# A change to a kernel

A Trainium2 kernel in raw Bass. Each change is traced through the code before it is run; then its result is given, and at the end why.

## The inputs

From the reference program:

~~~python
kernel_name = 'mk_seq_postln_d1_jaxref_r8_1211c7'
~~~

The reference program's inputs, by name, type and shape:

~~~text
L0_attn_hidden_states: float32 [2, 1024, 256]
L0_attn_Wqkv: float32 [8192, 256]
L0_attn_Wz: float32 [4096, 256]
L0_attn_Wb: float32 [32, 256]
L0_attn_Wa: float32 [32, 256]
L0_attn_conv_w: float32 [8192, 4]
L0_attn_dt_bias: float32 [32]
L0_attn_A_log: float32 [32]
L0_attn_norm_w: float32 [128]
L0_attn_Wout: float32 [256, 4096]
L0_ffn_weight: float32 [256, 256]
L0_ffn_scale_weight: float32 [256]
L0_ffn_bias: float32 [256]
~~~

## The kernel

This version passes the check below.

~~~python
from contextlib import ExitStack
import numpy as np
import concourse.bass as bass
from concourse import mybir
from concourse.alu_op_type import AluOpType as ALU
F32 = mybir.dt.float32
ACT = mybir.ActivationFunctionType
P = 128
HID = 256
KT = HID // P
NB = 2
NV = 2
U = NB * NV
KH = 16
NVH = KH * NV
SEQ = 1024
NC = SEQ // P
ITEMS = KH * NC
AHEAD = 3
TAPS = 4
WIN = P + TAPS - 1
NX = NC + AHEAD
RING = 4
BLK = 16
NBLK = P // BLK
LANES = NBLK * U
TILES = 6
WCOLS = TILES * KT * P
WSLOT = WCOLS + 4 * TAPS
NSC = 5
L2_EPS = 1e-6
RMS_EPS = 1e-6
LN_EPS = 1e-5
C_ID, C_LE, C_GT, C_ONE, C_OFF, C_LOW, C_END = (
    0, P, 2 * P, 3 * P, 4 * P, 5 * P, 5 * P + BLK * BLK)
def build(nc, xwin, xtok, wall, wab, dtb, alog, normw, wout, fw, fscale, fbias, const, out):
    ctx = ExitStack()
    with ctx:
        def sb(name, shape, dt=F32):
            return ctx.enter_context(nc.sbuf_tensor(name, shape, dt))
        def sem(name):
            return ctx.enter_context(nc.semaphore(name))
        xw = sb("xw", [P, NX, KT, NB, WIN])
        wh = sb("wh", [P, WSLOT])
        wo = sb("wo", [P, KH + 1, NV, HID])
        cst = sb("cst", [P, C_END])
        sc = sb("sc", [P, ITEMS + AHEAD, NSC, U])
        acc = sb("acc", [P, NC, NB, HID])
        nw = sb("nw", [P, 1])
        state = sb("state", [P, NB, NV, P])
        ident, le, gt = cst[:, C_ID:C_ID + P], cst[:, C_LE:C_LE + P], cst[:, C_GT:C_GT + P]
        ones, off = cst[:, C_ONE:C_ONE + P], cst[:, C_OFF:C_OFF + P]
        kq = sb("kq", [P, RING, NB, 2, P])
        zs = sb("zs", [P, RING, U, P])
        vt = sb("vt", [P, RING, U, P])
        kd = sb("kd", [P, RING, U, P])
        mp = sb("mp", [P, RING, U, 2, P])
        si = sb("si", [P, RING, NSC, U])
        tq = sb("tq", [P, RING, 4])
        moff = sb("moff", [P, 2, U, P])
        tu = sb("tu", [P, 2, 2, U, P])
        ufin = sb("ufin", [P, U, P])
        early = mp[:].rearrange("p r u n i -> p (r u n i)")
        tt, ta, tb, la, ea, eb = (early[:, 512 * n:512 * (n + 1)].rearrange("p (m h) -> p m h", h=NVH) for n in range(6))
        gall = early[:, 3072:3584].rearrange("p (m u) -> p m u", u=U)
        nega = early[:, 3584:3584 + NVH]
        rows = sb("rows", [P, 2 * NVH])
        wabs = sb("wabs", [P, KT, 2 * NVH])
        ckq = sb("ckq", [P, NB, 2, P])
        cv = sb("cv", [P, NB, NV, P])
        vch = sb("vch", [P, NB, NV, P])
        gle = sb("gle", [P, U, P])
        dec = sb("dec", [P, U, P])
        junk = sb("junk", [P, 8, P])
        ss = sb("ss", [P, 4])
        rec = sb("rec", [P, 4])
        bp = sb("bp", [P, U])
        wk = sb("wk", [P, U])
        nk = sb("nk", [P, NB])
        half = sb("half", [P, U])
        mhalf = sb("mhalf", [P, U])
        n1, n1t, n2 = (sb(n, [P, U, P]) for n in ("n1", "n1t", "n2"))
        v1, v2 = sb("v1", [P, U, P]), sb("v2", [P, U, P])
        lanes = sb("lanes", [LANES, BLK, BLK])
        tl = sb("tl", [LANES, 2, BLK, BLK])
        step_ = BLK * P + BLK
        m_flat = nc.dram_tensor("m_rows", (U * NBLK * step_,), F32).ap()
        m_rows = m_flat.rearrange("(u x) -> u x", u=U)[:, 0:P * P].rearrange("u (r i) -> r u i", i=P)
        m_diagonal = m_flat.rearrange("(l x) -> l x", x=step_)[:, 0:BLK * P].rearrange(
            "l (a i) -> l a i", a=BLK)[:, :, 0:BLK]
        from_lanes = nc.dram_tensor("from_lanes", (NBLK, 2, U, BLK, BLK), F32).ap()
        prod = sb("prod", [LANES, BLK * BLK])
        dl = sb("dl", [P, U, P])
        ys = sb("ys", [P, U, P])
        os_ = sb("os", [P, U, P])
        og = sb("og", [P, U, P])
        eq = sb("eq", [P, NB])
        sso, var, rstd = sb("sso", [P, U]), sb("var", [P, U]), sb("rstd", [P, U])
        ps = [ctx.enter_context(nc.psum_tensor(f"bank{i}", [P, 512], F32)) for i in range(8)]
        def bank(g, a=None, b=None):
            v = ps[g % 8][:]
            if a is None:
                return v
            return v[:, 0:a * b].rearrange("p (a b) -> p a b", a=a)
        in_x, in_w, in_c, in_wo = sem("in_x"), sem("in_w"), sem("in_c"), sem("in_wo")
        in_acc, lanes_in, lanes_via, blocks_out, blocks_via, outs = (
            sem(n) for n in "in_acc lanes_in lanes_via blocks_out blocks_via outs".split())
        (p_k, p_q, p_v0, p_v1, p_z, p_ks, p_qs, p_n, p_nt, p_n2, p_v1m, p_v2m, p_v3m, p_v4m, p_y, p_py,
         p_up, p_qkt, p_vt, p_d, p_kk, p_ot, p_wo) = (sem("pe_" + n) for n in (
            "k q v0 v1 z ks qs n nt n2 inv1 inv2 inv3 inv4 y py up qkt vt d kk ot wo").split())
        a_tap, a_thz, a_thkq, a_thv, a_n, a_nt, a_n2, a_o1, a_y, a_ss, a_sso, a_dec = (
            sem("act_" + n) for n in "tap thz thkq thv n nt n2 o1 y ss sso dec".split())
        (d_cvk, d_cvq, d_cv0, d_cv1, d_kq, d_v, d_z, d_dl, d_nt, d_v1, d_v2, d_v3, d_u, d_o, d_s, d_tq, d_rec, d_bp,
         d_wk, d_kd, d_vt, d_mp, d_var, d_on, d_og, d_acc, d_eq, d_si) = (sem("dve_" + n) for n in (
            "cvk cvq cv0 cv1 kq v z dl nt v1 v2 v3 u o s tq rec bp wk kd vt mp var on og acc eq si").split())
        d_tap = [sem(f"dve_tap_{n}") for n in ("k", "q", "v0", "v1")]
        g_le, g_off, g_pm, g_blk, g_nk, g_rstd, g_step = (
            sem("pool_" + n) for n in "le off p blk nk rstd step".split())
        pre, pre_a, pre_d, pre_p = sem("pre"), sem("pre_act"), sem("pre_dve"), sem("pre_pe")
        def wait(eng, s, value):
            if isinstance(value, int) and value <= 0:
                return
            eng.wait_ge(s, value)
        def bc(ap, at, n):
            v = ap.unsqueeze(at)
            shape = list(v.shape)
            shape[at] = n
            return v.broadcast_to(shape)
        def by_batch(ap):
            return ap.rearrange("p (b v) -> p b v", b=NB)
        def slots(eng, body):
            for t in range(-AHEAD, 0):
                body(t, t % RING, t + AHEAD, None)
            with eng.Fori(0, KH) as kh:
                with eng.Fori(0, NC // RING) as lap:
                    for r in range(RING):
                        body(kh * NC + lap * RING + r, r, lap * RING + r + AHEAD, (kh, lap))
        over = xw[:].rearrange("p a b c d -> p (a b c d)")
        wfo = sb("wfo", [P, KT, HID])
        wfi = sb("wfi", [P, KT, HID])
        fsc = sb("fsc", [P, KT])
        brow = sb("brow", [P, HID])
        yt = [kq[:, n].rearrange("p b n i -> p (b n) i") for n in range(RING)]
        stats = sb("stats", [P, NC * NB, 6])
        mv = sb("mv", [P, NC * NB, 2])
        lrs = sb("lrs", [P, NC * NB])
        nhalf = sb("nhalf", [P, NC * NB])
        f_in, f_w, f_wt, f_wc, f_b, f_h, f_st, f_mv, f_eps, f_rs, f_y, f_t, f_tc, f_o = (
            sem("last_" + n) for n in "in w wt wc b h st mv eps rs y t tc o".split())
        block = ctx.enter_context(nc.Block())
        @block.sync
        def _(sp):
            sp.dma_start(xw[:], xwin).then_inc(in_x, 16)
            sp.dma_start(cst[:], const).then_inc(in_c, 16)
            sp.dma_start(wabs[:], wab).then_inc(in_c, 16)
            sp.dma_start(rows[:, 0:NVH], dtb.broadcast_to([P, NVH])).then_inc(in_c, 16)
            sp.dma_start(rows[:, NVH:2 * NVH], alog.broadcast_to([P, NVH])).then_inc(in_c, 16)
            sp.dma_start(nw[:], normw).then_inc(in_c, 16)
            sp.dma_start(wh[:], wall[0]).then_inc(in_w, 16)
            sp.dma_start(wo[:], wout).then_inc(in_wo, 16)
            sp.dma_start(wfo[:], fw).then_inc(f_in, 16)
            sp.dma_start(fsc[:], fscale).then_inc(f_in, 16)
            sp.dma_start(brow[:], fbias.broadcast_to([P, HID])).then_inc(f_in, 16)
            sp.dma_start(acc[:, 1:NC], xtok[:, 0:NC - 1]).then_inc(in_acc, 16)
            sp.dma_start(acc[:, 0], xtok[:, NC - 1]).then_inc(in_acc, 16)
            registers = []
            count_step = (4, 16, 1, 16 * NBLK, 16, 32, 1)
            def count_at(t):
                mb = t + 2
                return (4 * (mb + 1), 16 * mb, mb, 16 * NBLK * (mb - 1), 16 * (mb + 1), 32 * mb, t + 1)
            def body(t, r, cx, loop):
                steady = not isinstance(t, int)
                mb, rb, rt = t + 2, (r + 2) % RING, (r + 1) % 2
                if not steady:
                    counts = count_at(t)
                (mt_m, lanes_m, solved_m, placed_m, lanes_via_m, via_m, read_m) = registers if steady else counts
                back = steady or mb > 0
                if steady or mb >= 0:
                    wait(sp, d_mp, mt_m)
                    wait(sp, lanes_in, lanes_m)
                    sp.dma_start(m_rows, mp[:, rb, :, 0, :]).then_inc(lanes_via, 16)
                if back:
                    wait(sp, g_blk, solved_m)
                    wait(sp, blocks_out, placed_m)
                    for h in range(2):
                        sp.dma_start(from_lanes[:, h].rearrange("p u a b -> u p (a b)"),
                                     tl[:, h].rearrange("l a b -> l (a b)")).then_inc(blocks_via, 16)
                if steady or mb >= 0:
                    sp.wait_ge(lanes_via, lanes_via_m)
                    sp.dma_start(lanes[:], m_diagonal).then_inc(lanes_in, 16)
                if back:
                    sp.wait_ge(blocks_via, via_m)
                    wait(sp, d_acc, read_m)
                    for p in range(NBLK):
                        sp.dma_start(tu[BLK * p:BLK * (p + 1), rt, :, :, BLK * p:BLK * (p + 1)],
                                     from_lanes[p].rearrange("h u a b -> a (h u) b")).then_inc(blocks_out, 16)
                if steady:
                    for c, up in zip(registers, count_step):
                        sp.reg_add(c, c, up)
                elif t == -1:
                    for first_ in count_at(0):
                        registers.append(sp.alloc_register(f"count{len(registers)}"))
                        sp.reg_mov(registers[-1], first_)
            slots(sp, body)
            sp.wait_ge(lanes_in, 16 * (ITEMS + AHEAD - 1))
            sp.wait_ge(blocks_out, 16 * NBLK * (ITEMS + AHEAD - 2))
            for c in range(NC):
                sp.wait_ge(f_y, NC + c + 1)
                sp.dma_start(out[c], acc[:, (c + 1) % NC]).then_inc(outs, 16)
            sp.wait_ge(outs, 16 * NC)
        @block.tensor
        def _(pe):
            pe.wait_ge(in_x, 16)
            pe.wait_ge(in_c, 16 * 5)
            for cb in range(NC * NB):
                c, b = divmod(cb, NB)
                for k in range(KT):
                    last = nc.tensor.matmul(
                        ps[cb // 8][:, (cb % 8) * 64:(cb % 8 + 1) * 64], xw[:, c, k, b, TAPS - 1:WIN],
                        wabs[:, k, :], start=k == 0, stop=k == KT - 1)
            last.then_inc(pre_p, 1)
            pe.wait_ge(pre_d, 14)
            for n, tri in enumerate((le, gt, ones)):
                last = nc.tensor.matmul(ps[2 + n][:], tri, gall.rearrange("p a b -> p (a b)"), start=True, stop=True)
            last.then_inc(pre_p, 1)
            def body(t, r, cx, loop):
                steady = not isinstance(t, int)
                m1, m2, m3 = t + AHEAD, t + 1, t
                r1, r3 = (r + AHEAD) % RING, r
                e2 = (r + 1) % 2
                do2, do3 = steady or t + 1 >= 0, steady
                w = wh[:, 0:WCOLS].rearrange("p (n k c) -> p n k c", n=TILES, k=KT)
                def units(g, done, left, right):
                    for u in range(U):
                        last = nc.tensor.matmul(bank(g, U, P)[:, u], left(u), right(u), start=True, stop=True)
                    last.then_inc(done, 1)
                def project(g, n, done):
                    for k in range(KT):
                        last = nc.tensor.matmul(bank(g, NB, WIN), w[:, n, k, :], xw[:, cx, k, :, :],
                                                start=k == 0, stop=k == KT - 1)
                    last.then_inc(done, 1)
                def times_state(g, n, done):
                    for b in range(NB):
                        last = nc.tensor.matmul(bank(g, NB, 2 * P)[:, b], kq[:, r3, b, n, :],
                                                state[:, b].rearrange("p v d -> p (v d)"), start=True, stop=True)
                    last.then_inc(done, 1)
                if not steady:
                    wait(pe, a_dec, m1)
                if do3:
                    pe.wait_ge(a_nt, m3 + 1)
                    units(0, p_v1m, lambda u: n1[:, u], lambda u: tu[:, r3 % 2, 1, u])
                if steady and r == 1:
                    pe.wait_ge(in_w, loop[0] * 16 + loop[1] * 16 + 16)
                elif not steady and t == -AHEAD:
                    pe.wait_ge(in_w, 16)
                    pe.wait_ge(pre_a, 7)
                    pe.wait_ge(pre, 1)
                wait(pe, d_vt, m1)
                project(2, 0, p_k)
                wait(pe, d_mp, 4 * m1)
                project(4, 1, p_q)
                if do3:
                    pe.wait_ge(d_kd, m1)
                    pe.wait_ge(a_n2, m3 + 1)
                    pe.wait_ge(d_v1, m3 + 1)
                    units(1, p_v2m, lambda u: n2[:, u], lambda u: v1[:, u])
                    pe.wait_ge(d_on, m3 + 1)
                    times_state(5, 0, p_ks)
                    to_channels(m3)
                    pe.wait_ge(a_dec, m1)
                    pe.wait_ge(d_v2, m3 + 1)
                    units(3, p_v3m, lambda u: n2[:, u], lambda u: v2[:, u])
                    times_state(7, 1, p_qs)
                wait(pe, d_v2, m3 + 1)
                project(9, 2, p_v0)
                if do3:
                    pe.wait_ge(d_acc, m3 + 1)
                    pe.wait_ge(d_v3, m3 + 1)
                    units(6, p_v4m, lambda u: n2[:, u], lambda u: v2[:, u])
                pe.wait_ge(d_cvk, m1 + 1)
                project(10, 3, p_v1)
                pe.wait_ge(d_cvq, m1 + 1)
                zb = bank(12, U, P).rearrange("p (b v) i -> p v b i", b=NB)
                for v in range(NV):
                    for k in range(KT):
                        last = nc.tensor.matmul(zb[:, v], w[:, 4 + v, k, :], xw[:, cx, k, :, TAPS - 1:WIN],
                                                start=k == 0, stop=k == KT - 1)
                last.then_inc(p_z, 1)
                if do3:
                    pe.wait_ge(d_dl, 4 * (m3 + 1))
                    pe.wait_ge(d_u, m3 + 1)
                    units(11, p_y, lambda u: ufin[:, u], lambda u: dl[:, u])
                if do2:
                    pe.wait_ge(blocks_out, 16 * NBLK * (m2 + 1))
                    pe.wait_ge(g_off, m2 + 1)
                    units(13, p_n, lambda u: moff[:, e2, u], lambda u: tu[:, e2, 0, u])
                if do3:
                    pe.wait_ge(a_y, m3 + 1)
                    pe.wait_ge(g_pm, m3 + 1)
                    units(14, p_py, lambda u: mp[:, r3, u, 1, :], lambda u: ys[:, u])
                    pe.wait_ge(a_o1, 4 * (m3 + 1))
                    units(15, p_up, lambda u: kd[:, r3, u], lambda u: ys[:, u])
                if do2:
                    wait(pe, d_og, m3 + 1)
                    pe.wait_ge(a_n, m2 + 1)
                    for u in range(U):
                        last = nc.tensor.transpose(bank(16, U, P)[:, u], n1[:, u], ident)
                    last.then_inc(p_nt, 1)
                pe.wait_ge(d_cv0, m1 + 1)
                pe.wait_ge(d_kq, m1 + 1)
                for n in range(2 * NB):
                    last = nc.tensor.transpose(bank(17, 4, P)[:, n], kq[:, r1, n % NB, n // NB, :], ident)
                last.then_inc(p_qkt, 1)
                pe.wait_ge(d_v, m1 + 1)
                for u in range(U):
                    last = nc.tensor.transpose(bank(18, U, P)[:, u], vch[:, u // NV, u % NV, :], ident)
                last.then_inc(p_vt, 1)
                pe.wait_ge(g_le, m1 + 1)
                nc.tensor.matmul(bank(19), gt, gle[:].rearrange("p u i -> p (u i)"), start=True, stop=True).then_inc(p_d, 1)
                pe.wait_ge(d_z, m1 + 1)
                for b in range(NB):
                    last = nc.tensor.matmul(bank(20, NB, 2 * P)[:, b], kq[:, r1, b, 0, :],
                                            kq[:, r1, b].rearrange("p n i -> p (n i)"), start=True, stop=True)
                last.then_inc(p_kk, 1)
                if do2:
                    pe.wait_ge(a_n, m2 + 1)
                    pe.wait_ge(a_nt, m2 + 1)
                    units(21, p_n2, lambda u: n1t[:, u], lambda u: n1[:, u])
                if do3:
                    pe.wait_ge(d_o, m3 + 1)
                    out_project(m3, loop[0] + (1 if r else loop[1]))
            def to_channels(m):
                pe.wait_ge(d_on, m + 1)
                for u in range(U):
                    last = nc.tensor.transpose(bank(8, U, P)[:, u], os_[:, u], ident)
                last.then_inc(p_ot, 1)
            def out_project(m, head):
                pe.wait_ge(d_og, m + 1)
                for b in range(NB):
                    for v in range(NV):
                        last = nc.tensor.matmul(bank(22, NB, HID)[:, b], og[:, NV * b + v], wo[:, head, v, :],
                                                start=v == 0, stop=v == NV - 1)
                last.then_inc(p_wo, 1)
            pe.wait_ge(in_wo, 16)
            slots(pe, body)
            to_channels(ITEMS)
            pe.wait_ge(d_o, ITEMS)
            out_project(ITEMS, KH)
            pe.wait_ge(f_w, KT)
            pe.wait_ge(d_mp, 4 * (ITEMS + AHEAD))
            for k in range(KT):
                for o in range(KT):
                    last = nc.tensor.transpose(bank(4, 4, P)[:, KT * k + o], wfo[:, o, k * P:(k + 1) * P], ident)
            last.then_inc(f_wt, 1)
            def rows_to_channels(c):
                pe.wait_ge(f_y, c + 1)
                wait(pe, f_tc, c - 1)
                for b in range(NB):
                    for k in range(KT):
                        last = nc.tensor.transpose(bank(c % 2, 4, P)[:, KT * b + k],
                                                   acc[:, (c + 1) % NC, b, k * P:(k + 1) * P], ident)
                last.then_inc(f_t, 1)
            rows_to_channels(0)
            for c in range(NC):
                if c < NC - 1:
                    rows_to_channels(c + 1)
                pe.wait_ge(f_tc, c + 1)
                pe.wait_ge(f_wc, 1)
                wait(pe, f_h, c - 1)
                for b in range(NB):
                    for k in range(KT):
                        last = nc.tensor.matmul(bank(2 + c % 2, NB, HID)[:, b], yt[c % 2][:, KT * b + k], wfi[:, k],
                                                start=k == 0, stop=k == KT - 1)
                last.then_inc(f_o, 1)
        @block.scalar
        def _(act):
            act.wait_ge(pre_d, 3)
            nc.scalar.activation(ea, ta, ACT.Exp, scale=-1.0).then_inc(pre_a, 1)
            act.wait_ge(pre_a, 1)
            nc.scalar.activation(la, ea, ACT.Ln, bias=1.0).then_inc(pre_a, 1)
            nc.scalar.activation(eb, tb, ACT.Exp, scale=-1.0).then_inc(pre_a, 1)
            nc.scalar.activation(nega, rows[:, NVH:2 * NVH], ACT.Exp).then_inc(pre_a, 1)
            act.wait_ge(pre_p, 2)
            for n in range(3):
                nc.scalar.activation(sc[:, 0:ITEMS, 2 + n, :], ps[2 + n][:].rearrange("p (m u) -> p m u", u=U),
                                     ACT.Exp).then_inc(pre_a, 1)
            def body(t, r, cx, loop):
                steady = not isinstance(t, int)
                m1, m2, m3 = t + AHEAD, t + 1, t
                r1, r3 = (r + AHEAD) % RING, r
                do2, do3 = steady or t + 1 >= 0, steady
                taps = wh[:, WCOLS:WSLOT]
                def tap0(n, dst, g, s, before):
                    act.wait_ge(s, m1 + 1)
                    wait(act, before, m1)
                    nc.scalar.activation(dst, bank(g, NB, WIN)[:, :, 0:P], ACT.Copy,
                                         scale=taps[:, TAPS * n:TAPS * n + 1]).then_inc(a_tap, 1)
                def copy(dst, g, s, done, m, scale=1.0):
                    act.wait_ge(s, m + 1)
                    nc.scalar.activation(dst[:], bank(g, U, P), ACT.Copy, scale=scale).then_inc(done, 1)
                tap0(0, ckq[:, :, 0, :], 2, p_k, d_kq)
                tap0(1, ckq[:, :, 1, :], 4, p_q, d_kq)
                tap0(2, cv[:, :, 0, :], 9, p_v0, d_v)
                if do3:
                    act.wait_ge(p_ot, m3 + 1)
                    for u in range(U):
                        nc.scalar.activation(os_[:, u], bank(7, U, P)[:, u], ACT.Copy,
                                             scale=si[:, r3, 2, u:u + 1]).then_inc(a_o1, 1)
                tap0(3, cv[:, :, 1, :], 10, p_v1, d_v)
                act.wait_ge(d_cvk, m1 + 1)
                act.wait_ge(d_cvq, m1 + 1)
                nc.scalar.activation(kq[:, r1], ckq[:], ACT.Tanh, scale=0.5).then_inc(a_thkq, 1)
                if do3:
                    act.wait_ge(d_og, m3 + 1)
                act.wait_ge(p_z, m1 + 1)
                nc.scalar.activation(zs[:, r1], bank(12, U, P), ACT.Tanh, scale=0.5).then_inc(a_thz, 1)
                if do3:
                    copy(ys, 11, p_y, a_y, m3, -1.0)
                act.wait_ge(d_cv0, m1 + 1)
                act.wait_ge(d_cv1, m1 + 1)
                nc.scalar.activation(vch[:], cv[:], ACT.Tanh, scale=0.5).then_inc(a_thv, 1)
                if steady and r == 0:
                    with act.If(loop[1] > 0):
                        act.dma_start(wh[:], wall[loop[0] + 1]).then_inc(in_w, 16)
                if do2:
                    copy(n1, 13, p_n, a_n, m2)
                if do3:
                    act.wait_ge(d_o, m3 + 1)
                    for u in range(U):
                        nc.scalar.activation(junk[:, 4 + u], os_[:, u], ACT.Square,
                                             accum_out=sso[:, u:u + 1]).then_inc(a_sso, 1)
                if do2:
                    copy(n1t, 16, p_nt, a_nt, m2)
                act.wait_ge(p_qkt, m1 + 1)
                wait(act, d_tq, m1)
                for n in range(2 * NB):
                    nc.scalar.activation(junk[:, n], bank(17, 4, P)[:, n], ACT.Square,
                                         accum_out=ss[:, n:n + 1]).then_inc(a_ss, 1)
                act.wait_ge(p_d, m1 + 1)
                wait(act, d_mp, 4 * m1)
                nc.scalar.activation(dec[:], bank(19, U, P), ACT.Exp).then_inc(a_dec, 1)
                if do2:
                    copy(n2, 21, p_n2, a_n2, m2)
            slots(act, body)
            act.wait_ge(f_wt, 1)
            nc.scalar.activation(wfi[:].rearrange("p k o -> p (k o)"), bank(4), ACT.Copy).then_inc(f_wc, 1)
            for c in range(NC):
                act.wait_ge(f_t, c + 1)
                wait(act, f_o, c - 1)
                nc.scalar.activation(yt[c % 2], bank(c % 2, 4, P), ACT.Copy).then_inc(f_tc, 1)
        @block.vector
        def _(dve):
            nc.vector.memset(state[:], 0.0)
            nc.vector.memset(zs[:, RING - 1], 0.0).then_inc(d_acc, 1)
            nc.vector.memset(os_[:], 0.0).then_inc(d_on, 1)
            nc.vector.memset(tu[:], 0.0)
            nc.vector.memset(half[:], 0.5)
            nc.vector.memset(mhalf[:], -0.5)
            nc.vector.memset(sc[:, ITEMS:], 0.0).then_inc(pre, 1)
            dve.wait_ge(in_c, 16 * 5)
            dve.wait_ge(pre_p, 1)
            n_pre = [0]
            def step(ins):
                n_pre[0] += 1
                ins.then_inc(pre_d, 1)
            for h in range(2):
                ab = ps[h][:].rearrange("p (m n) -> p m n", m=8)
                nc.vector.tensor_tensor(tt[:, 8 * h:8 * h + 8], ab[:, :, NVH:2 * NVH], bc(rows[:, 0:NVH], 1, 8), ALU.add)
                last = nc.vector.tensor_copy(tb[:, 8 * h:8 * h + 8], ab[:, :, 0:NVH])
            step(last)
            dve.wait_ge(pre_d, 1)
            step(nc.vector.tensor_scalar(ta, tt, -1.0, None, ALU.mult))
            dve.wait_ge(pre_d, 2)
            step(nc.vector.tensor_tensor(ta, ta, tt, ALU.max))
            dve.wait_ge(pre_a, 4)
            step(nc.vector.tensor_scalar(eb, eb, 1.0, None, ALU.add))
            dve.wait_ge(pre_d, 4)
            step(nc.vector.reciprocal(eb, eb[:]))
            step(nc.vector.tensor_scalar(tt, tt, 0.0, None, ALU.max))
            dve.wait_ge(pre_d, 6)
            step(nc.vector.tensor_tensor(tt, tt, la, ALU.add))
            dve.wait_ge(pre_d, 7)
            dve.wait_ge(pre_a, 4)
            step(nc.vector.scalar_tensor_tensor(tt, tt, -1.0, bc(nega, 1, NC * NB), ALU.mult, ALU.mult))
            dve.wait_ge(pre_d, 8)
            for b in range(NB):
                src_g = tt.rearrange("p (c b) (k v) -> p b k c v", b=NB, v=NV)[:, b]
                src_b = eb.rearrange("p (c b) (k v) -> p b k c v", b=NB, v=NV)[:, b]
                by_item = lambda ap: ap.rearrange("p (k c) v -> p k c v", k=KH)
                step(nc.vector.tensor_copy(by_item(gall[:, :, NV * b:NV * b + NV]), src_g))
                step(nc.vector.tensor_copy(by_item(sc[:, 0:ITEMS, 0, NV * b:NV * b + NV]), src_g))
                step(nc.vector.tensor_copy(by_item(sc[:, 0:ITEMS, 1, NV * b:NV * b + NV]), src_b))
            dve.wait_ge(pre_a, 7)
            first = sc[:, 0:ITEMS].rearrange("p (k c) n u -> p c k n u", c=NC)[:, 0]
            for n in (2, 4):
                step(nc.vector.memset(first[:, :, n, :], 0.0))
            def body(t, r, cx, loop):
                steady = not isinstance(t, int)
                m1, m2, m3 = t + AHEAD, t + 1, t
                r1, r3 = (r + AHEAD) % RING, r
                e2 = (r + 1) % 2
                do2, do3 = steady or t + 1 >= 0, steady
                taps = wh[:, WCOLS:WSLOT]
                tiles = ((ckq[:, :, 0, :], 2, d_cvk), (ckq[:, :, 1, :], 4, d_cvq),
                         (cv[:, :, 0, :], 9, d_cv0), (cv[:, :, 1, :], 10, d_cv1))
                def conv(*steps):
                    for n, i in steps:
                        dst, g, done = tiles[n]
                        if i == 1:
                            dve.wait_ge(a_tap, 4 * m1 + n + 1)
                        else:
                            dve.wait_ge(d_tap[n], 2 * m1 + i - 1)
                        nc.vector.scalar_tensor_tensor(
                            dst, bank(g, NB, WIN)[:, :, i:i + P], taps[:, TAPS * n + i:TAPS * n + i + 1], dst,
                            ALU.mult, ALU.add).then_inc(d_tap[n] if i < TAPS - 1 else done, 1)
                def silu2(dst, x, tanh_done, done):
                    dve.wait_ge(tanh_done, m1 + 1)
                    nc.vector.scalar_tensor_tensor(dst, dst, 1.0, x, ALU.add, ALU.mult).then_inc(done, 1)
                flat = lambda ap: ap.rearrange("p a b i -> p (a b i)")
                if not steady and t == -AHEAD:
                    dve.wait_ge(pre, 1)
                    dve.wait_ge(pre_d, 16)
                nc.vector.tensor_scalar(si[:, r1], sc[:, m1], 1.0, None, ALU.mult).then_inc(d_si, 1)
                if do3:
                    dve.wait_ge(p_v1m, m3 + 1)
                    nc.vector.tensor_tensor(v1[:], tu[:, r3 % 2, 1], bank(0, U, P), ALU.subtract).then_inc(d_v1, 1)
                conv((0, 1), (0, 2))
                if do3:
                    dve.wait_ge(p_v2m, m3 + 1)
                    dve.wait_ge(d_v1, m3 + 1)
                    nc.vector.tensor_tensor(v2[:], v1[:], bank(1, U, P), ALU.add).then_inc(d_v2, 1)
                conv((0, 3), (1, 1), (1, 2), (1, 3))
                if do3:
                    dve.wait_ge(p_v3m, m3 + 1)
                    nc.vector.tensor_tensor(v2[:], v1[:], bank(3, U, P), ALU.add).then_inc(d_v3, 1)
                    dve.wait_ge(p_ks, m3 + 1)
                    for u in range(U):
                        nc.vector.scalar_tensor_tensor(dl[:, u], bank(5, U, P)[:, u], si[:, r3, 2, u:u + 1],
                                                       vt[:, r3, u], ALU.mult, ALU.subtract).then_inc(d_dl, 1)
                    gate(m3, (r + RING - 1) % RING)
                    dve.wait_ge(p_v4m, m3 + 1)
                    nc.vector.tensor_tensor(ufin[:], v1[:], bank(6, U, P), ALU.add).then_inc(d_u, 1)
                conv((2, 1), (2, 2), (3, 1), (2, 3), (3, 2), (3, 3))
                silu2(flat(kq[:, r1]), flat(ckq[:]), a_thkq, d_kq)
                silu2(zs[:, r1], bank(12, U, P), a_thz, d_z)
                wait(dve, p_vt, m1)
                silu2(flat(vch[:]), flat(cv[:]), a_thv, d_v)
                if do3:
                    dve.wait_ge(p_py, m3 + 1)
                    dve.wait_ge(a_o1, 4 * (m3 + 1))
                    nc.vector.tensor_tensor(os_[:], os_[:], bank(14, U, P), ALU.add).then_inc(d_o, 1)
                    dve.wait_ge(p_up, m3 + 1)
                    for u in range(U):
                        s_u = state[:, u // NV, u % NV]
                        nc.vector.scalar_tensor_tensor(s_u, s_u, si[:, r3, 4, u:u + 1], bank(15, U, P)[:, u],
                                                       ALU.mult, ALU.add).then_inc(d_s, 1)
                    nc.vector.tensor_scalar(eq[:], tq[:, r3, NB:2 * NB], 4 * RMS_EPS * 4 * P, None, ALU.mult).then_inc(d_eq, 1)
                    dve.wait_ge(d_eq, m3 + 1)
                    dve.wait_ge(a_sso, 4 * (m3 + 1))
                    nc.vector.scalar_tensor_tensor(by_batch(var[:]), by_batch(sso[:]), 4.0 / P, bc(eq[:], 2, NV),
                                                   ALU.mult, ALU.add).then_inc(d_var, 1)
                dve.wait_ge(a_ss, 4 * (m1 + 1))
                nc.vector.tensor_scalar(tq[:, r1], ss[:], 0.25, L2_EPS, ALU.mult, ALU.add).then_inc(d_tq, 1)
                dve.wait_ge(d_tq, m1 + 1)
                nc.vector.reciprocal(rec[:], tq[:, r1]).then_inc(d_rec, 1)
                dve.wait_ge(d_rec, m1 + 1)
                dve.wait_ge(d_si, m1 + 1)
                nc.vector.scalar_tensor_tensor(by_batch(bp[:]), bc(rec[:, 0:NB], 2, NV), 0.25, by_batch(si[:, r1, 1, :]),
                                               ALU.mult, ALU.mult).then_inc(d_bp, 1)
                dve.wait_ge(d_bp, m1 + 1)
                nc.vector.tensor_tensor(wk[:], bp[:], si[:, r1, 3, :], ALU.mult).then_inc(d_wk, 1)
                dve.wait_ge(d_wk, m1 + 1)
                dve.wait_ge(p_qkt, m1 + 1)
                nc.vector.tensor_tensor(
                    kd[:, r1].rearrange("p (b v) d -> p b v d", b=NB), bc(bank(17, 4, P)[:, 0:NB], 2, NV),
                    bc(by_batch(wk[:]), 3, P), ALU.mult).then_inc(d_kd, 1)
                dve.wait_ge(p_kk, m1 + 1)
                dve.wait_ge(a_dec, m1 + 1)
                for u in range(U):
                    nc.vector.scalar_tensor_tensor(
                        mp[:, r1, u], bank(20, 4, P)[:, 2 * (u // NV):2 * (u // NV) + 2], bp[:, u:u + 1],
                        bc(dec[:, u], 1, 2), ALU.mult, ALU.mult).then_inc(d_mp, 1)
                dve.wait_ge(p_vt, m1 + 1)
                dve.wait_ge(g_nk, m1 + 1)
                nc.vector.tensor_tensor(vt[:, r1].rearrange("p (b v) d -> p b (v d)", b=NB), bank(18, NB, 2 * P),
                                        bc(nk[:], 2, 2 * P), ALU.mult).then_inc(d_vt, 1)
                if do3:
                    dve.wait_ge(g_rstd, m3 + 1)
                    nc.vector.tensor_tensor(os_[:], os_[:], bc(rstd[:], 2, P), ALU.mult).then_inc(d_on, 1)
                    add_output(m3, loop[1] * RING + r)
            def gate(m, ring):
                dve.wait_ge(p_ot, m + 1)
                nc.vector.scalar_tensor_tensor(og[:], bank(8, U, P), nw[:, 0:1], zs[:, ring], ALU.mult, ALU.mult).then_inc(d_og, 1)
            def add_output(m, place):
                dve.wait_ge(p_wo, m + 1)
                a_c = acc[:, place].rearrange("p b h -> p (b h)")
                nc.vector.tensor_tensor(a_c, a_c, bank(22), ALU.add).then_inc(d_acc, 1)
            dve.wait_ge(f_in, 48)
            for k in range(KT):
                nc.vector.tensor_scalar(wfo[:, k], wfo[:, k], fsc[:, k:k + 1], None, ALU.mult).then_inc(f_w, 1)
            nc.vector.memset(nhalf[:], -0.5)
            dve.wait_ge(in_acc, 32)
            slots(dve, body)
            rows_ = lambda c: acc[:, (c + 1) % NC]
            part = NC * NB // 2
            def statistics(after, c):
                for b in range(NB):
                    nc.vector.bn_stats(stats[:, NB * c + b], rows_(c)[:, b]).then_inc(f_st, 1)
            def variances(after, h):
                dve.wait_ge(f_st, part * (2 * after + h + 1))
                for n in range(part * h, part * (h + 1)):
                    nc.vector.bn_aggr(mv[:, n], stats[:, n]).then_inc(f_mv, 1)
                dve.wait_ge(f_mv, part * (2 * after + h + 1))
                nc.vector.tensor_scalar(lrs[:, part * h:part * (h + 1)], mv[:, part * h:part * (h + 1), 1], LN_EPS,
                                        None, ALU.add).then_inc(f_eps, 1)
            def normalise(after, h):
                dve.wait_ge(f_rs, 2 * after + h + 1)
                for c in range(NC // 2 * h, NC // 2 * (h + 1)):
                    for b in range(NB):
                        n = NB * c + b
                        last = nc.vector.tensor_scalar(rows_(c)[:, b], rows_(c)[:, b], mv[:, n, 0:1], lrs[:, n:n + 1],
                                                       ALU.subtract, ALU.mult)
                    last.then_inc(f_y, 1)
            gate(ITEMS, RING - 1)
            dve.wait_ge(d_acc, ITEMS + 1)
            for c in range(NC // 2):
                statistics(0, c)
            variances(0, 0)
            add_output(ITEMS, 0)
            dve.wait_ge(d_acc, ITEMS + 2)
            for c in range(NC // 2, NC):
                statistics(0, c)
            variances(0, 1)
            normalise(0, 0)
            normalise(0, 1)
            for c in range(NC):
                dve.wait_ge(f_o, c + 1)
                dve.wait_ge(f_b, c + 1)
                a_c = rows_(c).rearrange("p b h -> p (b h)")
                nc.vector.tensor_tensor(a_c, a_c, bank(2 + c % 2), ALU.add).then_inc(f_h, 1)
                dve.wait_ge(f_h, c + 1)
                statistics(1, c)
                if c == NC // 2 - 1:
                    variances(1, 0)
                elif c == NC // 2:
                    normalise(1, 0)
            variances(1, 1)
            normalise(1, 1)
        @block.gpsimd
        def _(pool):
            steps = 2 + 2 * (BLK - 2)
            def body(t, r, cx, loop):
                steady = not isinstance(t, int)
                m1, mb, m3 = t + AHEAD, t + 2, t
                r1, rb, r3 = (r + AHEAD) % RING, (r + 2) % RING, r
                eb_ = (r + 2) % 2
                def key_norm():
                    pool.wait_ge(d_tq, m1 + 1)
                    wait(pool, d_vt, m1)
                    nc.gpsimd.tensor_tensor(nk[:], tq[:, r1, 0:NB], half[:, 0:NB], ALU.pow).then_inc(g_nk, 1)
                def output_norm():
                    if steady:
                        pool.wait_ge(d_var, m3 + 1)
                        nc.gpsimd.tensor_tensor(rstd[:], var[:], mhalf[:], ALU.pow).then_inc(g_rstd, 1)
                pool.wait_ge(d_si, m1 + 1)
                wait(pool, p_d, m1)
                nc.gpsimd.tensor_tensor(gle[:], bc(si[:, r1, 0, :], 2, P), bc(le, 1, U), ALU.mult).then_inc(g_le, 1)
                if steady or mb >= 0:
                    wait(pool, d_mp, 4 * (mb + 1))
                    wait(pool, p_nt, mb - 1)
                    nc.gpsimd.tensor_tensor(moff[:, eb_], mp[:, rb, :, 0, :], bc(off, 1, U), ALU.mult).then_inc(g_off, 1)
                    nc.gpsimd.tensor_tensor(mp[:, rb, :, 1, :], mp[:, rb, :, 1, :], bc(le, 1, U), ALU.mult).then_inc(g_pm, 1)
                    pool.wait_ge(lanes_in, 16 * (mb + 1))
                    wait(pool, blocks_via, 32 * mb)
                    done = 0
                    def own():
                        pool.wait_ge(g_step, steps * mb + done)
                    low = cst[0:LANES, C_LOW:C_END].rearrange("p (a b) -> p a b", a=BLK)
                    all1 = bc(cst[0:LANES, C_ONE:C_ONE + BLK], 1, BLK)
                    one = cst[0:LANES, C_ONE:C_ONE + BLK]
                    nc.gpsimd.tensor_tensor(tl[:, 0], lanes[:].rearrange("p a b -> p b a"), low, ALU.mult).then_inc(g_step, 1)
                    done += 1
                    own()
                    diagonal = tl[:, 0].rearrange("p a b -> p (a b)")[:, 0::BLK + 1]
                    nc.gpsimd.tensor_tensor(diagonal, one, one, ALU.mult).then_inc(g_step, 1)
                    done += 1
                    for j in range(1, BLK - 1):
                        n = BLK - 1 - j
                        part = prod[:, 0:n * j].rearrange("p (i c) -> p i c", i=n)
                        own()
                        nc.gpsimd.tensor_tensor(part, bc(lanes[:, j, j + 1:], 2, j), bc(tl[:, 0, j, 0:j], 1, n),
                                                ALU.mult).then_inc(g_step, 1)
                        done += 1
                        own()
                        nc.gpsimd.tensor_tensor(tl[:, 0, j + 1:, 0:j], tl[:, 0, j + 1:, 0:j], part,
                                                ALU.subtract).then_inc(g_step, 1)
                        done += 1
                    key_norm()
                    own()
                    nc.gpsimd.tensor_tensor(tl[:, 1], tl[:, 0].rearrange("p a b -> p b a"), all1, ALU.mult).then_inc(g_blk, 1)
                else:
                    key_norm()
                output_norm()
            slots(pool, body)
            part = NC * NB // 2
            def inverse_root(after, h):
                pool.wait_ge(f_eps, 2 * after + h + 1)
                v = lrs[:, part * h:part * (h + 1)]
                nc.gpsimd.tensor_tensor(v, v, nhalf[:, 0:part], ALU.pow).then_inc(f_rs, 1)
            inverse_root(0, 0)
            inverse_root(0, 1)
            for c in range(NC):
                pool.wait_ge(f_t, c + 1)
                nc.gpsimd.tensor_tensor(acc[:, (c + 1) % NC], acc[:, (c + 1) % NC], bc(brow[:], 1, NB),
                                        ALU.add).then_inc(f_b, 1)
                if c == NC // 2:
                    inverse_root(1, 0)
            inverse_root(1, 1)
    return nc
def constants():
    i = np.arange(P)
    c = np.zeros((P, C_END), np.float32)
    c[:, C_ID:C_ID + P] = np.eye(P)
    c[:, C_LE:C_LE + P] = i[:, None] <= i[None, :]
    c[:, C_GT:C_GT + P] = i[:, None] > i[None, :]
    c[:, C_ONE:C_ONE + P] = 1
    c[:, C_OFF:C_OFF + P] = (i[:, None] // BLK) < (i[None, :] // BLK)
    j = np.arange(BLK)
    c[:, C_LOW:C_END] = -(j[:, None] > j[None, :]).astype(np.float32).reshape(1, -1)
    return c
def kernel(L0_attn_hidden_states, L0_attn_Wqkv, L0_attn_Wz, L0_attn_Wb, L0_attn_Wa, L0_attn_conv_w, L0_attn_dt_bias,
           L0_attn_A_log, L0_attn_norm_w, L0_attn_Wout, L0_ffn_weight, L0_ffn_scale_weight, L0_ffn_bias):
    import concourse.bacc as bacc
    from concourse.bass_utils import run_bass_kernel_spmd
    x = np.asarray(L0_attn_hidden_states)
    xt = np.zeros((NB, HID, SEQ + TAPS - 1), x.dtype)
    xt[:, :, TAPS - 1:] = x.transpose(0, 2, 1)
    win = np.stack([xt[:, :, (c % NC) * P:(c % NC) * P + WIN] for c in range(NX)])
    win = win.reshape(NX, NB, KT, P, WIN).transpose(3, 0, 2, 1, 4)
    wqkv, cw = np.asarray(L0_attn_Wqkv), np.asarray(L0_attn_conv_w)
    kd_ = KH * P
    def heads(a):
        q, k, v = a[:kd_], a[kd_:2 * kd_], a[2 * kd_:]
        v = v.reshape(KH, NV, P, -1)
        return [k.reshape(KH, P, -1), q.reshape(KH, P, -1), v[:, 0], v[:, 1]]
    z = np.asarray(L0_attn_Wz).reshape(KH, NV, P, HID)
    tiles = np.stack(heads(wqkv) + [z[:, 0], z[:, 1]], 1)
    wt = tiles.reshape(KH, TILES, P, KT, P).transpose(0, 4, 1, 3, 2).reshape(KH, P, WCOLS)
    taps = np.stack(heads(cw), 1).transpose(0, 2, 1, 3).reshape(KH, P, 4 * TAPS)
    wall = np.concatenate([wt, taps], 2)
    wall = np.concatenate([wall, wall[:1]], 0)
    wab = np.concatenate([np.asarray(L0_attn_Wb), np.asarray(L0_attn_Wa)], 0)
    wab = wab.reshape(2 * NVH, KT, P).transpose(2, 1, 0)
    wout = np.asarray(L0_attn_Wout).reshape(HID, KH, NV, P).transpose(3, 1, 2, 0)
    wout = np.concatenate([wout[:, :1], wout], 1)
    arrays = dict(
        xwin=win, xtok=x.reshape(NB, NC, P, HID).transpose(2, 1, 0, 3), wall=wall, wab=wab,
        dtb=np.asarray(L0_attn_dt_bias)[None], alog=np.asarray(L0_attn_A_log)[None],
        normw=np.asarray(L0_attn_norm_w)[:, None], wout=wout,
        fw=np.asarray(L0_ffn_weight).reshape(KT, P, HID).transpose(1, 0, 2),
        fscale=np.asarray(L0_ffn_scale_weight).reshape(KT, P).T, fbias=np.asarray(L0_ffn_bias)[None],
        const=constants())
    arrays = {n: np.ascontiguousarray(a) for n, a in arrays.items()}
    nc = bacc.Bacc("TRN2", target_bir_lowering=False, num_devices=1)
    args = {n: nc.dram_tensor(n, a.shape, mybir.dt.from_np(a.dtype), kind="ExternalInput").ap() for n, a in arrays.items()}
    out = nc.dram_tensor("out", (NB, SEQ, HID), F32, kind="ExternalOutput").ap()
    build(nc, out=out.rearrange("b (c p) h -> c p b h", c=NC), **args)
    r = run_bass_kernel_spmd(nc, [arrays], core_ids=[0])
    return r.results[0]["out"]
~~~

## The check

Each version is built for the chip and then run in the instruction-level simulator with its race detector on. The run must end, and the outputs must be finite and agree with the reference within bounds. A version can fail by a data race, a semaphore race, a deadlock, NaN or inf, wrong values, a read of memory that it has not written, or a refusal by the build. The simulator fills memory that was never written with NaN and refuses most reads of bytes that still belong to an earlier tile. The race detector takes semaphore waits and drains, with what follows from them, as order. Queue order serves between TensorE's matmuls and transposes, except in the row-tile case below; on another engine it does not order a compute instruction's write after an earlier compute instruction's read, whatever the distance. It also counts as data races, when nothing orders them, two engines on one PSUM bank and 32-partition quadrant, reads included; two matmuls from different row tiles of one tiling mode into one bank and quadrant; and two Pool instructions in which different Q7 cores both read or both write the same 16 partitions, the cores being counted from each operand's start partition. A wait on an engine's compute instruction covers its earlier compute instructions. Most reads of SBUF or PSUM bytes last written under another tensor's name are refused, padding included.

## Change 1, to the kernel above

~~~diff
--- before.py
+++ after.py
@@ -260,25 +260,26 @@
                 wait(pe, d_mp, 4 * m1)
                 project(4, 1, p_q)
                 if do3:
+                    pe.wait_ge(d_on, m3 + 1)
+                    pe.wait_ge(a_n2, m3 + 1)
+                    times_state(5, 0, p_ks)
                     pe.wait_ge(d_kd, m1)
                     pe.wait_ge(a_n2, m3 + 1)
                     pe.wait_ge(d_v1, m3 + 1)
                     units(1, p_v2m, lambda u: n2[:, u], lambda u: v1[:, u])
-                    pe.wait_ge(d_on, m3 + 1)
-                    times_state(5, 0, p_ks)
                     to_channels(m3)
+                    times_state(7, 1, p_qs)
                     pe.wait_ge(a_dec, m1)
                     pe.wait_ge(d_v2, m3 + 1)
                     units(3, p_v3m, lambda u: n2[:, u], lambda u: v2[:, u])
-                    times_state(7, 1, p_qs)
                 wait(pe, d_v2, m3 + 1)
                 project(9, 2, p_v0)
+                pe.wait_ge(d_cvk, m1 + 1)
+                project(10, 3, p_v1)
                 if do3:
                     pe.wait_ge(d_acc, m3 + 1)
                     pe.wait_ge(d_v3, m3 + 1)
                     units(6, p_v4m, lambda u: n2[:, u], lambda u: v2[:, u])
-                pe.wait_ge(d_cvk, m1 + 1)
-                project(10, 3, p_v1)
                 pe.wait_ge(d_cvq, m1 + 1)
                 zb = bank(12, U, P).rearrange("p (b v) i -> p v b i", b=NB)
                 for v in range(NV):
@@ -400,12 +401,13 @@
                     nc.scalar.activation(dst[:], bank(g, U, P), ACT.Copy, scale=scale).then_inc(done, 1)
                 tap0(0, ckq[:, :, 0, :], 2, p_k, d_kq)
                 tap0(1, ckq[:, :, 1, :], 4, p_q, d_kq)
-                tap0(2, cv[:, :, 0, :], 9, p_v0, d_v)
                 if do3:
                     act.wait_ge(p_ot, m3 + 1)
+                    act.wait_ge(p_qs, m3 + 1)
                     for u in range(U):
                         nc.scalar.activation(os_[:, u], bank(7, U, P)[:, u], ACT.Copy,
                                              scale=si[:, r3, 2, u:u + 1]).then_inc(a_o1, 1)
+                tap0(2, cv[:, :, 0, :], 9, p_v0, d_v)
                 tap0(3, cv[:, :, 1, :], 10, p_v1, d_v)
                 act.wait_ge(d_cvk, m1 + 1)
                 act.wait_ge(d_cvq, m1 + 1)
@@ -429,13 +431,13 @@
                     for u in range(U):
                         nc.scalar.activation(junk[:, 4 + u], os_[:, u], ACT.Square,
                                              accum_out=sso[:, u:u + 1]).then_inc(a_sso, 1)
-                if do2:
-                    copy(n1t, 16, p_nt, a_nt, m2)
                 act.wait_ge(p_qkt, m1 + 1)
                 wait(act, d_tq, m1)
                 for n in range(2 * NB):
                     nc.scalar.activation(junk[:, n], bank(17, 4, P)[:, n], ACT.Square,
                                          accum_out=ss[:, n:n + 1]).then_inc(a_ss, 1)
+                if do2:
+                    copy(n1t, 16, p_nt, a_nt, m2)
                 act.wait_ge(p_d, m1 + 1)
                 wait(act, d_mp, 4 * m1)
                 nc.scalar.activation(dec[:], bank(19, U, P), ACT.Exp).then_inc(a_dec, 1)
@@ -524,23 +526,27 @@
                 if do3:
                     dve.wait_ge(p_v1m, m3 + 1)
                     nc.vector.tensor_tensor(v1[:], tu[:, r3 % 2, 1], bank(0, U, P), ALU.subtract).then_inc(d_v1, 1)
-                conv((0, 1), (0, 2))
+                conv((0, 1), (0, 2), (0, 3), (1, 1))
                 if do3:
                     dve.wait_ge(p_v2m, m3 + 1)
                     dve.wait_ge(d_v1, m3 + 1)
                     nc.vector.tensor_tensor(v2[:], v1[:], bank(1, U, P), ALU.add).then_inc(d_v2, 1)
-                conv((0, 3), (1, 1), (1, 2), (1, 3))
-                if do3:
-                    dve.wait_ge(p_v3m, m3 + 1)
-                    nc.vector.tensor_tensor(v2[:], v1[:], bank(3, U, P), ALU.add).then_inc(d_v3, 1)
                     dve.wait_ge(p_ks, m3 + 1)
                     for u in range(U):
                         nc.vector.scalar_tensor_tensor(dl[:, u], bank(5, U, P)[:, u], si[:, r3, 2, u:u + 1],
                                                        vt[:, r3, u], ALU.mult, ALU.subtract).then_inc(d_dl, 1)
+                conv((1, 2))
+                if do3:
+                    dve.wait_ge(p_v3m, m3 + 1)
+                    nc.vector.tensor_tensor(v2[:], v1[:], bank(3, U, P), ALU.add).then_inc(d_v3, 1)
+                conv((1, 3))
+                if do3:
                     gate(m3, (r + RING - 1) % RING)
+                conv((2, 1))
+                if do3:
                     dve.wait_ge(p_v4m, m3 + 1)
                     nc.vector.tensor_tensor(ufin[:], v1[:], bank(6, U, P), ALU.add).then_inc(d_u, 1)
-                conv((2, 1), (2, 2), (3, 1), (2, 3), (3, 2), (3, 3))
+                conv((2, 2), (3, 1), (2, 3), (3, 2), (3, 3))
                 silu2(flat(kq[:, r1]), flat(ckq[:]), a_thkq, d_kq)
                 silu2(zs[:, r1], bank(12, U, P), a_thz, d_z)
                 wait(dve, p_vt, m1)
@@ -574,16 +580,16 @@
                 nc.vector.tensor_tensor(
                     kd[:, r1].rearrange("p (b v) d -> p b v d", b=NB), bc(bank(17, 4, P)[:, 0:NB], 2, NV),
                     bc(by_batch(wk[:]), 3, P), ALU.mult).then_inc(d_kd, 1)
+                dve.wait_ge(p_vt, m1 + 1)
+                dve.wait_ge(g_nk, m1 + 1)
+                nc.vector.tensor_tensor(vt[:, r1].rearrange("p (b v) d -> p b (v d)", b=NB), bank(18, NB, 2 * P),
+                                        bc(nk[:], 2, 2 * P), ALU.mult).then_inc(d_vt, 1)
                 dve.wait_ge(p_kk, m1 + 1)
                 dve.wait_ge(a_dec, m1 + 1)
                 for u in range(U):
                     nc.vector.scalar_tensor_tensor(
                         mp[:, r1, u], bank(20, 4, P)[:, 2 * (u // NV):2 * (u // NV) + 2], bp[:, u:u + 1],
                         bc(dec[:, u], 1, 2), ALU.mult, ALU.mult).then_inc(d_mp, 1)
-                dve.wait_ge(p_vt, m1 + 1)
-                dve.wait_ge(g_nk, m1 + 1)
-                nc.vector.tensor_tensor(vt[:, r1].rearrange("p (b v) d -> p b (v d)", b=NB), bank(18, NB, 2 * P),
-                                        bc(nk[:], 2, 2 * P), ALU.mult).then_inc(d_vt, 1)
                 if do3:
                     dve.wait_ge(g_rstd, m3 + 1)
                     nc.vector.tensor_tensor(os_[:], os_[:], bc(rstd[:], 2, P), ALU.mult).then_inc(d_on, 1)
@@ -654,14 +660,6 @@
                 m1, mb, m3 = t + AHEAD, t + 2, t
                 r1, rb, r3 = (r + AHEAD) % RING, (r + 2) % RING, r
                 eb_ = (r + 2) % 2
-                def key_norm():
-                    pool.wait_ge(d_tq, m1 + 1)
-                    wait(pool, d_vt, m1)
-                    nc.gpsimd.tensor_tensor(nk[:], tq[:, r1, 0:NB], half[:, 0:NB], ALU.pow).then_inc(g_nk, 1)
-                def output_norm():
-                    if steady:
-                        pool.wait_ge(d_var, m3 + 1)
-                        nc.gpsimd.tensor_tensor(rstd[:], var[:], mhalf[:], ALU.pow).then_inc(g_rstd, 1)
                 pool.wait_ge(d_si, m1 + 1)
                 wait(pool, p_d, m1)
                 nc.gpsimd.tensor_tensor(gle[:], bc(si[:, r1, 0, :], 2, P), bc(le, 1, U), ALU.mult).then_inc(g_le, 1)
@@ -695,12 +693,14 @@
                         nc.gpsimd.tensor_tensor(tl[:, 0, j + 1:, 0:j], tl[:, 0, j + 1:, 0:j], part,
                                                 ALU.subtract).then_inc(g_step, 1)
                         done += 1
-                    key_norm()
                     own()
                     nc.gpsimd.tensor_tensor(tl[:, 1], tl[:, 0].rearrange("p a b -> p b a"), all1, ALU.mult).then_inc(g_blk, 1)
-                else:
-                    key_norm()
-                output_norm()
+                pool.wait_ge(d_tq, m1 + 1)
+                wait(pool, d_vt, m1)
+                nc.gpsimd.tensor_tensor(nk[:], tq[:, r1, 0:NB], half[:, 0:NB], ALU.pow).then_inc(g_nk, 1)
+                if steady:
+                    pool.wait_ge(d_var, m3 + 1)
+                    nc.gpsimd.tensor_tensor(rstd[:], var[:], mhalf[:], ALU.pow).then_inc(g_rstd, 1)
             slots(pool, body)
             part = NC * NB // 2
             def inverse_root(after, h):
~~~

### Trace

1. Hunks in order.
- PE, first hunk: `times_state(5, 0, p_ks)` moves ahead of `units(1, ...)` with its own `d_on` and `a_n2` waits. `times_state(7, 1, p_qs)` moves ahead of `units(3, ...)`. `project(10, 3, p_v1)` moves ahead of `units(6, ...)`. Banks 5, 1, 0, 7, 3, 2, 6.
- ACT: the `os_` copies from bank 7 move before `tap0(2, ...)` and gain `act.wait_ge(p_qs, m3 + 1)`.
- ACT: `copy(n1t, 16, ...)` (bank 0) moves after the four `ss` squares (bank 17 = 1).
- DVE: conv steps are interleaved with v2, dl (earlier), v3, gate and ufin.
- DVE: `vt` (bank 18 = 2) moves before the `mp` products (bank 20 = 4).
- Pool: `key_norm` and `output_norm` are inlined. `nk` now follows the `g_blk` instruction.

2. Does early `times_state(5)` overwrite bank 5 under a reader? Bank 5 is also 13 and 21. Its last earlier use is `units(21)`, read by ACT `copy(n2, 21, ...)` in slot t-1, whose m2 is t, so a_n2 becomes t+1 = m3+1. The added wait is exactly that. At t=0, slot -1 produced a_n2 = 1, which is the value needed. The `units(13)` result was read under a_n, earlier on ACT.

3. Are its operands ready? `state` is written by the d_s instructions of slot t-1, which precede that slot's d_on on DVE. d_on starts at 1 from the `os_` memset, which follows the `state` memset, so `d_on >= m3+1` covers d_s, or the zeroing when t=0. `kq[:, r3]` was finished three slots earlier. Bank 7 for `times_state(7)` was last read by d_s (bank 15), also under d_on. The a_dec wait guards bank 3 (19) and still stands before `units(3)`.

4. `to_channels` writes bank 0 (8). v1 read bank 0, and `pe.wait_ge(d_v1, m3 + 1)` stands earlier, before `units(1)`. `units(1)` writes bank 1 after the d_kd wait, which is still ahead of it. ACT's squares of bank 17 precede kd through a_ss.

5. Does `project(10)` lose cover in its earlier place? It writes bank 2. Readers are tap0(0) and conv(0,*); `d_cvk` at m1+1 follows (0,3), and (0,1) had waited on a_tap. `units(6)` keeps `d_acc` for bank 6 (22) and `d_v3` for v2. `project(9)` keeps `d_v2` for bank 1. In the prologue, where `d_v2` is skipped, `wait(pe, d_vt, m1)` covers kd, since kd still precedes vt on DVE.

6. ACT's `os_` copies formerly ran behind p_v0, which implied p_qs. The new line `act.wait_ge(p_qs, m3 + 1)` replaces that. The write of `os_` comes after PE's transpose read (p_ot) and after DVE's multiply (d_on before p_ot). ACT's own previous Square reads lead to a_sso, d_var, d_on and p_ot. PE rewrites bank 7 (15) only after `a_o1`. The count 4*m1+n+1 on a_tap is unaffected, because the taps keep their order and a_o1 is a separate semaphore.

7. Is there a cycle among PE, ACT and DVE at a middle slot, t=4 (m1=7, m3=4)? PE issues v1m, p_k, p_q, then ks (d_on 5, a_n2 5, both from slot 3). DVE does v1, then (0,1), (0,2), (0,3), (1,1), needing a_tap 29 and 30, which need only p_k and p_q. PE issues v2m after d_v1, then ot and qs, with no later dependency. DVE does v2 and dl. PE's v3m needs d_v2 5, and v0 follows. d_cvk 8 is already past, so v1 projects into bank 2. DVE does (1,2), v3, (1,3), then gate on p_ot. ACT has p_ot and p_qs, copies os_, then tap0(2) on p_v0. Conv (2,1) needs a_tap 31, which is available. PE's `units(6)` needs d_acc 5 from slot 3 and d_v3 5. DVE's ufin follows. No wait points forward.

8. Same-engine hazards on DVE. (0,3) still waits `d_tap[0]` at 2*m1+2, and (1,3) does the same on its own semaphore. dl reads bank 5 after p_ks; PE rewrites bank 5 in `units(13)` after the `d_dl` wait. v3 rewrites v2 after p_v3m, which implies d_v2 and the PE read. ufin reads v1, whose next write sits behind p_y work by way of d_u. gate reads `zs[:, (r + RING - 1) % RING]`, which is r1; ACT overwrites it only after `act.wait_ge(d_og, m3 + 1)`. The Trainium skill says VectorE program order does not make a same-engine read after a write safe; each such pair here has a semaphore.

9. The n1t copy now sits behind `p_qkt`. PE reaches p_qkt after p_nt, needing d_cv0 and d_kq and no a_nt, so there is no cycle. `units(21)` waits a_nt before reading n1t. Bank 0 is next written by `units(0)` behind a_nt. At the tail, `to_channels(ITEMS)` rewrites bank 0, but PE already waited a_nt in the last `units(21)`.

10. vt before mp: who used d_vt as proof that mp was done? Waiters are `project(2)` (bank 2, read by vt itself) and Pool's nk write (read by vt itself). Bank 4 has its own `wait(pe, d_mp, 4 * m1)`; dec has `wait(act, d_mp, 4 * m1)`. DVE's next write of bp comes after a_tap and a_ss, which descend from p_q, which waited on d_mp, so the mp reads of bp are ordered first. kd and wk are covered by d_vt. The final `pe.wait_ge(d_mp, 4 * (ITEMS + AHEAD))` now covers vt as well.

11. vt now holds mp until `g_nk`, which follows Pool's whole inversion. Could the inversion need this slot's mp? At slot t, mb = t+2; Pool needs d_mp 4*(t+3) = 4*m1, from slot t-1. lanes_in 16*(mb+1) comes from SP, which needs that same d_mp, g_blk = mb (slot t-1), and earlier blocks_out. p_nt at mb-1 = t+1 is from slot t-1. So g_nk rests on earlier slots plus d_tq of this slot, which DVE increments before vt. At t=-3, mb=-1 skips the inversion, and nk runs on d_tq 1.

12. Does dropping nk from ahead of `own()` break Pool order? `own()` still guards the last tl[:, 0] subtraction before tl[:, 1] is written. nk touches other memory, and all operands start at partition 0, so the Q7 cores match. SP's lanes overwrite still waits on g_blk, which covers the Pool reads. rstd still waits d_var, and DVE's earlier read of rstd precedes that d_var.

13. PSUM pairs: ACT on bank 1 (tap0(2)) follows project(9), hence d_v2; ACT squares of bank 1 precede kd through a_ss; DVE's vt read of bank 2 follows p_vt. The Trainium skill's rule of one engine per bank and quadrant holds by these semaphores.

14. Forecast: no unordered access, circular wait or unwritten read was found, and the arithmetic is unchanged. The riskiest new access is `times_state(5)` into bank 5 ahead of the old waits, closed by the added `pe.wait_ge(a_n2, m3 + 1)`; next is vt waiting on the late g_nk, closed because the inversion uses only the previous slot's mp. A pass is expected.

Verdict before the run: it passes the check (chance of passing: 92 in 100).

### Result

The version passed the check.

## Why change 1 passed

A near version read memory that it had not written, or went out of bounds:

~~~text
RuntimeError: Attempt to read data for psum tensor bank7 (id: 8) accessed memory that's uninitialized
~~~

From that version to this one:

~~~diff
--- before.py
+++ after.py
@@ -404,4 +404,5 @@
                 if do3:
                     act.wait_ge(p_ot, m3 + 1)
+                    act.wait_ge(p_qs, m3 + 1)
                     for u in range(U):
                         nc.scalar.activation(os_[:, u], bank(7, U, P)[:, u], ACT.Copy,
~~~

The most exposed edit is on ScalarE. The `os_` copies read `bank(7, U, P)`, which `times_state(7, 1, p_qs)` fills. In the original kernel they came after `tap0(2, ..., 9, p_v0, d_v)`. TensorE issued `project(9, 2, p_v0)` after `times_state(7, 1, p_qs)`, so the wait on p_v0 covered bank 7 as well.

The change moves the copies ahead of that tap. On TensorE, `to_channels(m3)` precedes `times_state(7, 1, p_qs)` both before and after the change, so `act.wait_ge(p_ot, m3 + 1)` alone does not imply that bank 7 is filled. The added `act.wait_ge(p_qs, m3 + 1)` orders it.

The near version lacks only that line, and the simulator reported a read of uninitialised bank7. The code fits the first steady slot, t = 0. The preamble writes banks 0 to 4, the prologue never uses bank 7, and `units(15, p_up, ...)` comes after `a_o1`. Nothing has therefore written bank 7 before this slot's `times_state(7, 1, p_qs)`. The message does not name the instruction, but the only other reader of bank 7, VectorE's `state` update, waits on p_up, so the reader is the `os_` copy.

The deciding rule comes from the code and the message: a cross-engine read needs a wait implying its producer. The Trainium skill also says the engines run independently and synchronise through semaphores.

On a chip. No chip run of this version is shown, and a pass in the simulator leaves that open.

The trace in hindsight. The forecast was right. Step 6 decided it: p_v0 formerly implied p_qs, and the new wait replaces that cover. The near run confirms this.

One slip in step 7: a_tap 29 and 30 "need only p_k and p_q". `tap0` also has `wait(act, before, m1)`, so d_kq must reach 7; the preceding slot supplies that, and the no-cycle finding stands.

Step 14 ranked `times_state(5)` as riskiest, while the near run failed on bank 7. A version without the added a_n2 wait is not run. The pass settles, in the simulator, the doubts about a cycle and about the late `g_nk`. No step rested on left-out lines.

To carry over. When a consumer is moved ahead of another wait on its engine, or its producer is moved on its own engine, check whether the remaining waits still imply that producer; if not, it needs a wait that does, such as one on the producer's own semaphore.
